# A change to a kernel

A Trainium2 kernel in raw Bass. Each change is traced through the code before it is run; then its result is given, and at the end why.

## The inputs

From the reference program:

~~~python
kernel_name = 'mk_vit_tower_d1_tok_img1024_r4_00c221'
~~~

The reference program's inputs, by name, type and shape:

~~~text
x: float32 [64, 3, 84, 84]
L0_tok_pixel_masks: float32 [4, 1, 168, 168]
L0_tok_conv_w: float32 [256, 3, 14, 14]
L0_tok_class_emb: float32 [256]
L0_tok_la_ln_q_g: float32 [256]
L0_tok_la_ln_q_b: float32 [256]
L0_tok_la_wq: float32 [256, 256]
L0_tok_la_ln_kv_g: float32 [256]
L0_tok_la_ln_kv_b: float32 [256]
L0_tok_la_wkv: float32 [256, 512]
L0_tok_la_proj_w: float32 [256, 256]
L0_tok_la_proj_b: float32 [256]
L0_tok_ga_ln_q_g: float32 [256]
L0_tok_ga_ln_q_b: float32 [256]
L0_tok_ga_wq: float32 [256, 256]
L0_tok_ga_ln_kv_g: float32 [256]
L0_tok_ga_ln_kv_b: float32 [256]
L0_tok_ga_wkv: float32 [256, 512]
L0_tok_ga_proj_w: float32 [256, 256]
L0_tok_ga_proj_b: float32 [256]
L0_tok_mod_w: float32 [256, 256]
L0_tok_mod_b: float32 [256]
L0_attn_Wq: float32 [2, 256, 256]
L0_attn_Wk: float32 [2, 256, 256]
L0_attn_Wv: float32 [2, 256, 256]
L0_attn_Wb: float32 [2, 256, 8]
L0_attn_Wo: float32 [2, 256, 256]
L0_attn_onorm_w: float32 [2, 32]
L0_attn_norm1_w: float32 [2, 256]
L0_attn_norm2_w: float32 [2, 256]
L0_attn_Wg: float32 [2, 256, 1408]
L0_attn_Wd: float32 [2, 704, 256]
L0_attn_final_norm_w: float32 [256]
L0_ffn_w_gate: float32 [704, 256]
L0_ffn_w_up: float32 [704, 256]
L0_ffn_w_down: float32 [256, 704]
~~~

## The kernel

This version passes the check below. Parts that the changes do not touch are left out, as marked.

~~~python
from contextlib import ExitStack
import concourse.bass as bass
from concourse import mybir
ALU = mybir.AluOpType
ACT = mybir.ActivationFunctionType
AX = mybir.AxisListType
F32 = mybir.dt.float32
I32 = mybir.dt.int32
P = 128
C = 256
CH = C // P
H = 8
DH = C // H
HP = P // DH
IMGS = 64
SLOTS = 5
NT = IMGS * SLOTS
NW = 4 * IMGS
NP_ = 9
HD = 5
KC, KP = 5, 118
GRP = 3 * P
LAYERS = 2
INTER = 704
FC = 6
HALVES = 2
NG = 20
PJ = 5
NB = NG // 2
EPS_LN, EPS_RMS = 1e-5, 1e-6
SCALE = C ** -0.5
(V_CLS, V_LQG, V_LQB, V_LKG, V_LKB, V_LPB, V_GQG, V_GQB, V_GKG, V_GKB, V_GPB, V_MB, V_N1, V_N2, V_FW,
 V_ON) = (0, 2, 4, 6, 8, 10, 12, 14, 16, 18, 20, 22, 24, 28, 32, 34)
NVEC = 36
T_KV, T_Q, T_PR, T_GQ, T_GKV, T_GP, T_MOD = 0, 1024, 1536, 2048, 2560, 3584, 4096
NTW = 4608
L_Q, L_K, L_VB, L_B, L_O, L_G, L_D = 0, 512, 1024, 1552, 1568, 2080, 4896
NLW = 6432
K_ID, K_BLK, K_AP, K_IC, K_LV, K_L0T = 0, 128, 256, 384, 416, 576
NK = 608
X_BANK, H_BANK = (4, 5, 0), (4, 0, 2)
LEVELS = 5
NBW = INTER // 16
ROUND_HALF = 1.5 * 2 ** 22
TIE_DOWN = 1.0 - 2.0 ** -22
def build(nc, xp, cw_d, vec_d, wt_d, wl_d, wf_d, cst_d, out):
    ctx = ExitStack()
    with ctx:
        def sb(name, shape, dt=F32):
            return ctx.enter_context(nc.sbuf_tensor(name, shape, dt))
        class Names:
            pass
        vec = sb("vec", [P, NVEC])
        cst = sb("cst", [P, NK])
        cwb = sb("cwb", [P, 2 * KC * C])
        cmean = sb("cmean", [KP, KC])
        wt = sb("wt", [P, NTW])
        wkvg = sb("wkvg", [P, CH, 2 * C])
        wl = sb("wl", [P, NLW])
        wf = sb("wf", [P, 6 * INTER])
        wguT = sb("wguT", [P, CH, 2 * INTER])
        wdT = sb("wdT", [P, FC, C])
        ones = sb("ones", [P, P])
        big = sb("big", [P, 6 * KC * GRP])
        pecT = sb("pecT", [P, CH, 18 * P])
        sq = sb("sq", [P, CH, 9 * P])
        xs = sb("xs", [KP, HALVES, KC, P])
        redT = sb("redT", [P, CH, NW])
        redc = sb("redc", [P, CH, P])
        redq = sb("redq", [P, CH, P])
        rsr = sb("rsr", [P, P])
        lnq = sb("lnq", [P, CH, P])
        q_sb = sb("q_sb", [P, HALVES, C])
        kvb = sb("kvb", [P, 2 * C])
        prod = sb("prod", [P, 2, C])
        sc = sb("sc", [P, HALVES, NP_, H])
        qkb = sb("qkb", [P, HALVES, H])
        rk = sb("rk", [P, HALVES, NP_])
        mx = sb("mx", [P, H])
        sm = sb("sm", [P, H])
        agg = sb("agg", [P, C])
        aggT = sb("aggT", [P, CH, P])
        locT = sb("locT", [P, CH, NW])
        clsv = sb("clsv", [P, 16])
        u = sb("u", [P, CH, H])
        gmx = sb("gmx", [P, CH, IMGS])
        gsum = sb("gsum", [P, CH, IMGS])
        gag = sb("gag", [P, CH, IMGS])
        hT0 = sb("hT0", [P, CH, NT])
        xT = sb("xT", [P, CH, NT])
        cw = cwb[0:KP, 0:KC * C].rearrange("p (k n) -> p k n", k=KC)
        cwc = cwb[0:KP, KC * C:].rearrange("p (k n) -> p k n", k=KC)
        hT = cwb[:, 0:640].rearrange("p (j n) -> p j n", j=CH)
        sqx = cwb[:, 640:1280].rearrange("p (j n) -> p j n", j=CH)
        sg = cwb[:, 1280:1920].rearrange("p (j n) -> p j n", j=CH)
        rs = cwb[:, 1920:1920 + NT]
        xg = big[0:KP, :].rearrange("p (g k n) -> p g k n", g=6, k=KC)
        apm = big[:, 0:NG * P].rearrange("p (g n) -> p g n", g=NG)
        ttc = big[:, NG * P:NG * (P + 32)].rearrange("p (g n) -> p g n", g=NG)
        qf = sq[:, :, :].rearrange("p a b -> p (a b)")
        ge = qf[:, 0:512].rearrange("p (j w t) -> p j w t", j=CH, w=4)
        rsg = qf[:, 512:512 + NW]
        wbx = qf[:, 768:1280].rearrange("p (c h d) -> p c h d", c=CH, h=H)
        ux = big[:, 4608:5120].rearrange("p (c h d) -> p c h d", c=CH, h=H)
        v_sb = big[:, 0:HALVES * NP_ * C].rearrange("p (a n c) -> p a n c", a=HALVES, n=NP_)
        lga = big[:, 10240:10752].rearrange("p (j n) -> p j n", j=CH)
        lga2 = big[:, 10880:11392].rearrange("p (j n) -> p j n", j=CH)
        oT = big[:, 10240:10880].rearrange("p (j n) -> p j n", j=CH)
        pf = pecT[:, :, :].rearrange("p a b -> p (a b)")
        skq = pf[:, 0:1280].rearrange("p (a j n) -> p a j n", a=2, j=CH)
        kqsq = pf[:, 1280:2560].rearrange("p (a j n) -> p a j n", a=2, j=CH)
        rkq = pf[:, 2560:3840].rearrange("p (a j n) -> p a j n", a=2, j=CH)
        bt = pf[:, 3840:4480].rearrange("p (j n) -> p j n", j=CH)
        sf = wf[:, :]
        kh = sf[:, 0:640].rearrange("p (j n) -> p j n", j=CH)
        kbq = sf[:, 640:1920].rearrange("p (a j n) -> p a j n", a=2, j=CH)
        act = sf[:, 1920:3840].rearrange("p (i n) -> p i n", i=FC)
        vf = wt[:, :]
        vs = vf[:, 0:640].rearrange("p (g n) -> p g n", g=NG)
        tb = vf[:, 640:660]
        bv = vf[:, 704:1344].rearrange("p (g n) -> p g n", g=NG)
        tc_ = vf[:, 1344:1984].rearrange("p (g n) -> p g n", g=NG)
        yc = vf[:, 1984:2624].rearrange("p (g n) -> p g n", g=NG)
        uc = vf[:, 2624:3264].rearrange("p (g n) -> p g n", g=NG)
        osb = vf[:, 3264:3904].rearrange("p (g n) -> p g n", g=NG)
        osq = vf[:, 3904:4544].rearrange("p (g n) -> p g n", g=NG)
        oss = sb("oss", [P, NG])
        h1 = sb("h1", [P, 3, C])
        xn = pf[:, 0:3 * C].rearrange("p (t n) -> p t n", t=3)
        stt = sb("stt", [P, 3, 6])
        mv = sb("mv", [P, 3, 2])
        rs3 = sb("rs3", [P, 3])
        xqT = pf[:, 3 * C:3 * C + CH * NT].rearrange("p (c n) -> p c n", c=CH)
        hh = big[:, 0:3 * INTER].rearrange("p (t n) -> p t n", t=3)
        sgu = big[:, 3 * INTER:4 * INTER]
        hqT = big[:, 3072:3072 + FC * NT].rearrange("p (i n) -> p i n", i=FC)
        qa = sb("qa", [P, 2, 48 * 16])
        qs = sb("qs", [P, 3, 48])
        ps = ctx.enter_context(nc.psum_tensor("ps", [P, 8, 512], F32))
        def bank32(b, r):
            return ps[r, b, 0:NT].rearrange("p (g n) -> p g n", n=32)
        def both(x, q):
            return x[32 * q:32 * q + 32, :, :].rearrange("p (a g) n -> p a (g n)", a=2)
        ident = cst[:, K_ID:K_ID + P]
        blk = cst[:, K_BLK:K_BLK + P]
        map_ = cst[:, K_AP:K_AP + P]
        ic = cst[:, K_IC:K_IC + 32]
        wkv = wt[:, T_KV:T_KV + 1024].rearrange("p (c n) -> p c n", c=CH)
        gwkv = wt[:, T_GKV:T_GKV + 1024].rearrange("p (c n) -> p c n", c=CH)
        def tw(at):
            return wt[:, at:at + 512].rearrange("p (c n) -> p c n", c=CH)
        def lw(at, n=C, c=CH):
            return wl[:, at:at + c * n].rearrange("p (c n) -> p c n", c=c)
        wvb = wl[:, L_VB:L_VB + 528].rearrange("p (c j n) -> p c j n", c=CH, j=2)
        wb = lw(L_B, H)
        wg = lw(L_G, 2 * INTER)
        wd = lw(L_D, C, FC)
        once = """sqsum vprod_low cw vecs consts tokw ffnw cwc wkvg ones conv copied squared xsum red_mm red mean_mm centered
            csq var_mm rstd lnq q_mm q kv_mm k_used v_kept stat_mm rk score softmax attn vprod agg aggr_t aggT
            proj_mm loc kvb_mm kvb cls_mm cls_c cls_v cls_n gq_mm u ga_mean ga_c ga_sq ga_var ga_rs ga_n ga_s ga_max
            ga_e ga_sum ga_gv ga_agg ga_proj h0 mod_mm x_mean x_c x_sq x_var x_rs wq wq_t wqT
            zeros fin_sq fin_ms fin_rs fin_y h1_t h1 stats rs3 xn xq xq_t xqT gu_mm gate hh hq hq_t hqT
            out_mm outs stored"""
        EACH = {
            "lwa": 16, "lwb": 16, "x": 4, "n_sq": 2, "n_ms": 2, "n_rs": 4, "h": 4, "k_mm": 1, "q2_mm": 1, "bt_mm": 1,
            "v_mm": 1, "silu": 10, "ss_mm": 2, "rkq": 4, "kq": 5, "wbx": 1, "ap_mm": 3, "ap": 3, "y_mm": 2 * (LEVELS - 1), "pairs": 8, "y": 2 * (LEVELS - 1),
            "z_mm": 2 * (LEVELS - 1), "t": 4 * LEVELS - 2, "u1_mm": 2, "u1": 1, "u1_two": 1, "r_mm": 2, "b2": 2, "u2_mm": 2, "u2": 1, "u2_two": 1,
            "o_mm": 1, "osq": 1, "oss": 1, "ors": 2, "on": 1, "o_t": 1, "oT": 3, "wo_mm": 2, "up_mm": FC, "sg": FC,
            "act": FC, "dn_mm": 2,
        }
        S = {n: ctx.enter_context(nc.semaphore("s_" + n)) for n in (*once.split(), *EACH)}
        s_x = [ctx.enter_context(nc.semaphore(f"s_patches{g}")) for g in range(6)]
        s_dq = ctx.enter_context(nc.semaphore("s_quant_step"))
        blk_ = ctx.enter_context(nc.Block())
        def load_layer(sp, l, what):
            if what == 0:
                sp.dma_start(wl[:, 0:L_G], wl_d[l, :, 0:L_G]).then_inc(S["lwa"], 16)
            else:
                sp.dma_start(wl[:, L_G:NLW], wl_d[l, :, L_G:NLW]).then_inc(S["lwb"], 16)
        @blk_.sync
        def _(sp):
            sp.dma_start(cw[:, :, :], cw_d).then_inc(S["cw"], 16)
            sp.dma_start(xg[:, 0], xp[0]).then_inc(s_x[0], 16)
            sp.dma_start(vec[:, :], vec_d).then_inc(S["vecs"], 16)
            sp.dma_start(cst[:, :], cst_d).then_inc(S["consts"], 16)
            sp.dma_start(xg[:, 1], xp[1]).then_inc(s_x[1], 16)
            sp.dma_start(wt[:, :], wt_d).then_inc(S["tokw"], 16)
            for g in range(2, 4):
                sp.dma_start(xg[:, g], xp[g]).then_inc(s_x[g], 16)
            sp.dma_start(wf[:, :], wf_d).then_inc(S["ffnw"], 16)
            for g in range(4, 6):
                sp.dma_start(xg[:, g], xp[g]).then_inc(s_x[g], 16)
            load_layer(sp, 0, 0)
            load_layer(sp, 0, 1)
            for l in range(1, LAYERS):
                sp.wait_ge(S["wo_mm"], EACH["wo_mm"] * (l - 1) + 2)
                load_layer(sp, l, 0)
                sp.wait_ge(S["dn_mm"], EACH["dn_mm"] * (l - 1) + 2)
                load_layer(sp, l, 1)
            o_v = out.rearrange("t s c -> s t c")
            for p in range(3):
                sp.wait_ge(S["outs"], p + 1)
                for a in range(2 if p < 2 else 1):
                    sp.dma_start(o_v[2 * p + a], h1[64 * a:64 * a + 64, p, :]).then_inc(S["stored"], 16)
            sp.wait_ge(S["stored"], 16 * SLOTS)
        @blk_.gpsimd
        def _(pool):
            nc.gpsimd.memset(ones[:, :], 1.0 / C).then_inc(S["ones"], 1)
            nc.gpsimd.memset(h1[:, 2, :], 0.0).then_inc(S["zeros"], 1)
            n = 0
            for g in range(6):
                pool.wait_ge(s_x[g], 16)
                hf = g // 3
                for a in range(3):
                    new = xg[:, g, :, a * P:(a + 1) * P]
                    if g % 3 == 0 and a == 0:
                        continue
                    old = xg[:, g, :, 0:P] if (g % 3 == 0 and a == 1) else xs[:, hf]
                    if n and not (g % 3 == 0 and a == 1):
                        pool.wait_ge(S["xsum"], n)
                    nc.gpsimd.tensor_tensor(xs[:, hf], old, new, ALU.add).then_inc(S["xsum"], 1)
                    n += 1
            for g in range(6):
                pool.wait_ge(S["squared"], 2 * g + 2)
                cols = slice(g % 3 * GRP, (g % 3 + 1) * GRP)
                nc.gpsimd.tensor_tensor(sq[:, 0, cols], sq[:, 0, cols], sq[:, 1, cols], ALU.add
                                        ).then_inc(S["sqsum"], 1)
            pool.wait_ge(S["attn"], 1)
            pool.wait_ge(S["v_kept"], 5)
            v0 = v_sb[:, 0].rearrange("p n (h d) -> p (n h) d", h=H)
            w0 = sc[:, 0].rearrange("p n h -> p (n h)").unsqueeze(2).broadcast_to([P, NP_ * H, DH])
            nc.gpsimd.tensor_tensor(v0, v0, w0, ALU.mult).then_inc(S["vprod"], 1)
            pool.wait_ge(S["attn"], 2)
            pool.wait_ge(S["v_kept"], 10)
            v1 = v_sb[:, 1, :, HD * DH:C].rearrange("p n (h d) -> p n h d", d=DH)
            w1 = sc[:, 1, :, HD:H].unsqueeze(3).broadcast_to([P, NP_, H - HD, DH])
            nc.gpsimd.tensor_tensor(v1, v1, w1, ALU.mult).then_inc(S["vprod"], 1)
            pool.wait_ge(S["wq_t"], 9)
            nc.gpsimd.memset(act[0:64, FC - 1, :], 0.0).then_inc(S["zeros"], 1)
            for l in range(LAYERS):
                pool.wait_ge(S["lwa"], EACH["lwa"] * l + 16)
                if l:
                    pool.wait_ge(S["bt_mm"], l)
                nc.gpsimd.tensor_copy(wbx[:, :, :, :].rearrange("p c h d -> p (c h) d"),
                                      wb.rearrange("p c h -> p (c h)").unsqueeze(2).broadcast_to([P, CH * H, DH])
                                      ).then_inc(S["wbx"], 1)
        def rsqrt(act_, out_, in_, sem, eps, scale=1.0, k=None, layer=None):
            nc.scalar.activation(out_, in_, ACT.Ln, bias=eps, scale=scale).then_inc(S[sem], 1)
            act_.wait_ge(S[sem], k if layer is None else EACH[sem] * layer + k)
            nc.scalar.activation(out_, out_, ACT.Exp, scale=-0.5).then_inc(S[sem], 1)
        @blk_.scalar
        def _(act_):
            nc.scalar.preload_act_table_set("natural_log_exp_and_others")
            def copy_group(g):
                for c in range(CH):
                    i = 2 * g + c
                    act_.wait_ge(S["conv"], i + 1)
                    nc.scalar.copy(pecT[:, c, g * GRP:(g + 1) * GRP], ps[:, i % 4, 0:GRP]).then_inc(S["copied"], 1)
            def square_group(g):
                if g == 3:
                    act_.wait_ge(S["stat_mm"], 1)
                for c in range(CH):
                    act_.wait_ge(S["copied"], 2 * g + c + 1)
                    nc.scalar.activation(sq[:, c, g % 3 * GRP:(g % 3 + 1) * GRP], pecT[:, c, g * GRP:(g + 1) * GRP],
                                         ACT.Square).then_inc(S["squared"], 1)
            copy_group(0)
            square_group(0)
            act_.wait_ge(S["cls_c"], 1)
            nc.scalar.activation(clsv[:, 2:4], clsv[:, 0:2], ACT.Square).then_inc(S["cls_v"], 1)
            copy_group(1)
            square_group(1)
            act_.wait_ge(S["cls_mm"], 2)
            rsqrt(act_, clsv[:, 4:5], ps[:, 7, 8:9], "cls_v", EPS_LN, k=2)
            act_.wait_ge(S["kvb_mm"], 1)
            nc.scalar.copy(kvb[:, :], ps[:, 6, :]).then_inc(S["kvb"], 1)
            copy_group(2)
            square_group(2)
            copy_group(3)
            square_group(3)
            def red_sq(hf):
                if hf:
                    act_.wait_ge(S["var_mm"], hf)
                act_.wait_ge(S["centered"], hf + 1)
                nc.scalar.activation(redq[:, :, :], redc[:, :, :], ACT.Square).then_inc(S["csq"], 1)
            def red_rs(hf):
                act_.wait_ge(S["var_mm"], hf + 1)
                if hf:
                    act_.wait_ge(S["lnq"], 4 * hf)
                rsqrt(act_, rsr[:, :], ps[:, 5, 128:256], "rstd", EPS_LN, k=2 * hf + 1)
            def q_copy(hf):
                act_.wait_ge(S["q_mm"], hf + 1)
                nc.scalar.copy(q_sb[:, hf, :], ps[:, 5, 256:512]).then_inc(S["q"], 1)
            def rk_half(hf):
                act_.wait_ge(S["stat_mm"], hf + 1)
                rsqrt(act_, rk[:, hf, :], ps[:, 7 - hf, 0:NP_], "rk", EPS_LN, k=2 * hf + 1)
            def keep_v(un):
                hf, uu = divmod(un, 5)
                n = min(2, NP_ - 2 * uu)
                act_.wait_ge(S["kv_mm"], un + 1)
                nc.scalar.copy(v_sb[:, hf, 2 * uu:2 * uu + n, :],
                               ps[:, 2 + un % 2, 0:n * C].rearrange("p (n c) -> p n c", n=n)
                               ).then_inc(S["v_kept"], 1)
            def weights_out(first, end):
                for i in range(first, end):
                    act_.wait_ge(S["wq_t"], i + 1)
                    b = 4 + i % 2
                    if i < 6:
                        nt = min(4, 11 * 2 - 4 * i)
                        dst = wguT[:, :, :].rearrange("p c (i n) -> p i c n", i=11)[:, 2 * i:2 * i + nt // 2]
                        nc.scalar.copy(dst, ps[:, b, 0:nt * P].rearrange("p (i c n) -> p i c n", c=2, n=P)
                                       ).then_inc(S["wqT"], 1)
                    elif i < 8:
                        k0 = 2 * (i - 6)
                        nc.scalar.copy(wdT[:, k0:k0 + 2, :],
                                       ps[:, b, :].rearrange("p (k n) -> p k n", k=2)).then_inc(S["wqT"], 1)
                    else:
                        nc.scalar.copy(wdT[:, 4, :], ps[:, b, 0:C]).then_inc(S["wqT"], 1)
                        nc.scalar.copy(wdT[0:64, 5, :], ps[0:64, b, C:2 * C]).then_inc(S["wqT"], 1)
            red_sq(0)
            red_rs(0)
            copy_group(4)
            square_group(4)
            q_copy(0)
            copy_group(5)
            square_group(5)
            rk_half(0)
            red_sq(1)
            keep_v(0)
            red_rs(1)
            keep_v(1)
            q_copy(1)
            for un in range(2, 5):
                keep_v(un)
            rk_half(1)
            act_.wait_ge(S["softmax"], 3)
            nc.scalar.activation(sc[:, 0], sc[:, 0], ACT.Exp, scale=SCALE).then_inc(S["score"], 1)
            for un in range(5, 10):
                keep_v(un)
            act_.wait_ge(S["softmax"], 8)
            nc.scalar.activation(sc[:, 1], sc[:, 1], ACT.Exp, scale=SCALE).then_inc(S["score"], 1)
            act_.wait_ge(S["ga_c"], 1)
            nc.scalar.activation(lga2[:, :, :], lga[:, :, :], ACT.Square).then_inc(S["ga_sq"], 1)
            act_.wait_ge(S["ga_var"], 1)
            rsqrt(act_, rsg, ps[:, 1, 0:NW], "ga_rs", EPS_LN, k=1)
            act_.wait_ge(S["ga_max"], 2)
            nc.scalar.activation(ge[:, :, :, :], ge[:, :, :, :], ACT.Exp, scale=SCALE).then_inc(S["ga_e"], 1)
            weights_out(0, 6)
            act_.wait_ge(S["x_c"], 1)
            nc.scalar.activation(sqx[:, :, :], xT[:, :, :], ACT.Square).then_inc(S["x_sq"], 1)
            weights_out(6, 9)
            act_.wait_ge(S["x_var"], 1)
            rsqrt(act_, rs[:, :], ps[:, 1, 0:NT], "x_rs", EPS_LN, k=1)
            def norm(l, half):
                act_.wait_ge(S["x"], EACH["x"] * l + 2 + 2 * half)
                nc.scalar.activation(sqx[:, :, :], xT[:, :, :], ACT.Square).then_inc(S["n_sq"], 1)
                act_.wait_ge(S["n_ms"], EACH["n_ms"] * l + half + 1)
                rsqrt(act_, rs[:, :], ps[:, 0, 0:NT], "n_rs", EPS_RMS, k=2 * half + 1, layer=l)
# ... lines 358 to 422 left out
            def x_across(p):
                n = P if p < 2 else 64
                act_.wait_ge(S["xq_t"], p + 1)
                nc.scalar.copy(xqT[:, :, P * p:P * p + n],
                               ps[:, X_BANK[p], 0:2 * n].rearrange("p (c n) -> p c n", c=2)).then_inc(S["xqT"], 1)
            def gate(p):
                n = P if p < 2 else 64
                act_.wait_ge(S["gu_mm"], p + 1)
                if p:
                    act_.wait_ge(S["hh"], p)
                b = 4 * (p % 2)
                nc.scalar.activation(sgu[0:n, :].rearrange("p (a n) -> p a n", a=2), ps[0:n, b:b + 2, 0:352],
                                     ACT.Silu).then_inc(S["gate"], 1)
            def h_across(p):
                n = P if p < 2 else 64
                b = H_BANK[p]
                act_.wait_ge(S["hq_t"], p + 1)
                nc.scalar.copy(hqT[:, 0:4, P * p:P * p + n],
                               ps[:, b, 0:4 * n].rearrange("p (k n) -> p k n", k=4)).then_inc(S["hqT"], 1)
                nc.scalar.copy(hqT[:, 4, P * p:P * p + n], ps[:, b + 1, 0:n]).then_inc(S["hqT"], 1)
                nc.scalar.copy(hqT[0:64, 5, P * p:P * p + n], ps[0:64, b + 1, n:2 * n]).then_inc(S["hqT"], 1)
# ... lines 444 to 453 left out
        def _(dve):
            v = nc.vector
            steps = [0]
            def step(ins):
                steps[0] += 1
                ins.then_inc(s_dq, 1)
                dve.wait_ge(s_dq, steps[0])
            def quant_scale(src, k=0):
                p, nb = src.shape[0], src.shape[1] // 16
                am, scl, ri = (qs[0:p, 3 * k + i, 0:nb] for i in range(3))
                step(v.tensor_reduce(am, src.rearrange("p (b n) -> p b n", n=16), AX.X, ALU.max,
                                     apply_absolute_value=True))
                step(v.tensor_scalar(scl, am, 1.0 / 6.0, 1e-12, ALU.mult, ALU.max))
                step(v.reciprocal(ri, scl))
                step(v.tensor_scalar(ri, ri, TIE_DOWN, None, ALU.mult))
            def quant_step(src, k=0):
                p, nb = src.shape[0], src.shape[1] // 16
                r, m = (qa[0:p, 2 * k + i, 0:16 * nb] for i in range(2))
                step(v.tensor_tensor(r.rearrange("p (b n) -> p b n", n=16), src.rearrange("p (b n) -> p b n", n=16),
                                     qs[0:p, 3 * k + 2, 0:nb].unsqueeze(2).broadcast_to([p, nb, 16]), ALU.mult))
                step(v.tensor_scalar(m.bitcast(I32), r.bitcast(I32), 0x7F800000, None, ALU.bitwise_and))
                step(v.tensor_scalar(m, m, 1.0, ROUND_HALF, ALU.max, ALU.mult))
            def quant_round(src, done, k=0):
                p, nb = src.shape[0], src.shape[1] // 16
                r, m = (qa[0:p, 2 * k + i, 0:16 * nb] for i in range(2))
                step(v.tensor_tensor(r, r, m, ALU.add))
                step(v.tensor_tensor(r, r, m, ALU.subtract))
                v.tensor_tensor(src.rearrange("p (b n) -> p b n", n=16), r.rearrange("p (b n) -> p b n", n=16),
                                qs[0:p, 3 * k + 1, 0:nb].unsqueeze(2).broadcast_to([p, nb, 16]), ALU.mult
                                ).then_inc(S[done], 1)
                dve.wait_ge(S[done], quantized.setdefault(done, 0) + 1)
                quantized[done] += 1
            def quantize(src, done):
                quant_scale(src)
                quant_step(src)
                quant_round(src, done)
            def weights(piece, part):
                src = wf[:, piece * INTER:(piece + 1) * INTER]
                if part == 0:
                    if piece == 0:
                        dve.wait_ge(S["ffnw"], 16)
                    quant_scale(src)
                elif part == 1:
                    quant_step(src)
                else:
                    quant_round(src, "wq")
# ... lines 500 to 504 left out
            dve.wait_ge(S["cwc"], 2)
            v.tensor_tensor(cwc[:, :, :], cw[:, :, :], cmean[:, :].unsqueeze(2).broadcast_to([KP, KC, C]),
                            ALU.subtract).then_inc(S["cwc"], 1)
            dve.wait_ge(S["tokw"], 16)
# ... lines 509 to 531 left out
            def red_a(hf):
                cols = slice(hf * P, (hf + 1) * P)
                dve.wait_ge(S["red_mm"], hf + 1)
                v.tensor_scalar(redT[:, :, cols], ps[:, 4, 0:C].rearrange("p (c n) -> p c n", c=2), 1.0 / NP_, None,
                                ALU.mult).then_inc(S["red"], 1)
            def red_b(hf):
                cols = slice(hf * P, (hf + 1) * P)
                dve.wait_ge(S["mean_mm"], hf + 1)
                dve.wait_ge(S["red"], hf + 1)
                v.tensor_tensor(redc[:, :, :], redT[:, :, cols],
                                ps[:, 5, 0:P].unsqueeze(1).broadcast_to([P, CH, P]), ALU.subtract
                                ).then_inc(S["centered"], 1)
            def red_c(hf):
                dve.wait_ge(S["rstd"], 2 * hf + 2)
                dve.wait_ge(S["centered"], hf + 1)
                if hf:
                    dve.wait_ge(S["q_mm"], hf)
                for c in range(CH):
                    v.scalar_tensor_tensor(lnq[:, c, :], redc[:, c, :], vec[:, V_LQG + c:V_LQG + c + 1], rsr[:, :],
                                           ALU.mult, ALU.mult).then_inc(S["lnq"], 1)
                dve.wait_ge(S["lnq"], 4 * hf + 2)
                for c in range(CH):
                    v.tensor_scalar(lnq[:, c, :], lnq[:, c, :], vec[:, V_LQB + c:V_LQB + c + 1], None,
                                    ALU.add).then_inc(S["lnq"], 1)
            ku = [0]
            def k_signal(ins):
                ku[0] += 1
                ins.then_inc(S["k_used"], 1)
            def scores_bias(hf):
                dve.wait_ge(S["q"], hf + 1)
                dve.wait_ge(S["kvb"], 1)
                if ku[0]:
                    dve.wait_ge(S["k_used"], ku[0])
                else:
                    dve.wait_ge(S["u"], 3)
                k_signal(v.tensor_tensor(prod[:, 0, :], q_sb[:, hf, :], kvb[:, 0:C], ALU.mult))
                dve.wait_ge(S["k_used"], ku[0])
                k_signal(v.tensor_reduce(qkb[:, hf, :], prod[:, 0, :].rearrange("p (h d) -> p h d", h=H), AX.X,
                                         ALU.add))
            def scores(un):
                hf, uu = divmod(un, 5)
                n = min(2, NP_ - 2 * uu)
                dve.wait_ge(S["kv_mm"], un + 1)
                dve.wait_ge(S["k_used"], ku[0])
                v.tensor_tensor(prod[:, 0:n, :], ps[:, un % 2, 0:n * C].rearrange("p (n c) -> p n c", n=n),
                                q_sb[:, hf, :].unsqueeze(1).broadcast_to([P, n, C]), ALU.mult
                                ).then_inc(S["k_used"], 1)
                ku[0] += 1
                dve.wait_ge(S["k_used"], ku[0])
                k_signal(v.tensor_reduce(sc[:, hf, 2 * uu:2 * uu + n, :].rearrange("p n h -> p (n h)"),
                                         prod[:, 0:n, :].rearrange("p n (h d) -> p (n h) d", h=H), AX.X, ALU.add))
            def softmax_a(hf):
                def nh(x):
                    return x.unsqueeze(1).broadcast_to([P, NP_, H])
# ... lines 586 to 598 left out
                def nh(x):
                    return x.unsqueeze(1).broadcast_to([P, NP_, H])
# ... lines 601 to 628 left out
            def local(hf):
                dve.wait_ge(S["aggr_t"], hf + 1)
                if hf:
                    dve.wait_ge(S["proj_mm"], hf)
                v.tensor_copy(aggT[:, :, :], ps[:, 4, 0:C].rearrange("p (c n) -> p c n", c=2)).then_inc(S["aggT"], 1)
                dve.wait_ge(S["proj_mm"], hf + 1)
                cols = slice(hf * P, (hf + 1) * P)
                for c in range(CH):
                    v.scalar_tensor_tensor(locT[:, c, cols], ps[:, 5, c * P:(c + 1) * P],
                                           vec[:, V_LPB + c:V_LPB + c + 1], redT[:, c, cols], ALU.add, ALU.add
                                           ).then_inc(S["loc"], 1)
# ... lines 640 to 735 left out
            def normed(l, half, at):
                dve.wait_ge(S["n_rs"], EACH["n_rs"] * l + 2 * half + 2)
                dve.wait_ge(S["x"], EACH["x"] * l + 2 + 2 * half)
                for c in range(CH):
                    w = vec[:, at + 2 * l + c:at + 2 * l + c + 1]
                    v.scalar_tensor_tensor(hT[:, c, :], xT[:, c, :], w, rs[:, :], ALU.mult, ALU.mult
                                           ).then_inc(S["h"], 1)
            def layer(l):
# ... lines 744 to 755 left out
                def pairs(b):
                    g = slice(NB * b, NB * (b + 1))
                    m = cst[:, K_L0T:K_L0T + 32].bitcast(I32)
                    dve.wait_ge(S["ap"], EACH["ap"] * l + 2 + b)
                    for q in range(4):
                        r = slice(32 * q, 32 * q + 32)
                        v.copy_predicated(ttc[r, g, :], m[r, :].unsqueeze(1).broadcast_to([32, NB, 32]),
                                          apm[r, g, 32 * (q % 2):32 * (q % 2) + 32]).then_inc(S["pairs"], 1)
                    dve.wait_ge(S["pairs"], EACH["pairs"] * l + 4 * b + 4)
                    v.transpose(tc_[:, g, :].rearrange("p g n -> p (g n)"),
                                ttc[:, g, :].rearrange("p g n -> p (g n)")).then_inc(S["t"], 1)
# ... lines 767 to 777 left out
                for lev in range(1, LEVELS):
                    m = cst[:, K_LV + 32 * lev:K_LV + 32 * lev + 32].bitcast(I32)
                    for b in range(2):
                        g = slice(NB * b, NB * (b + 1))
# ... lines 782 to 836 left out
            for p in range(3):
                dve.wait_ge(S["stats"], p + 1)
                v.bn_aggr(mv[:, p, :], stt[:, p, :]).then_inc(S["stats"], 1)
            dve.wait_ge(S["rs3"], 2)
            dve.wait_ge(S["stats"], 6)
            for p in range(3):
                v.tensor_scalar(xn[:, p, :], h1[:, p, :], mv[:, p, 0:1], rs3[:, p:p + 1], ALU.subtract, ALU.mult
                                ).then_inc(S["xn"], 1)
            dve.wait_ge(S["xn"], 3)
            for p in range(3):
                quantize(xn[:, p, :], "xq")
            for p in range(3):
                n = P if p < 2 else 64
                dve.wait_ge(S["gate"], p + 1)
                b = 4 * (p % 2)
                v.tensor_tensor(hh[0:n, p, :].rearrange("p (a n) -> p a n", a=2),
                                sgu[0:n, :].rearrange("p (a n) -> p a n", a=2), ps[0:n, b + 2:b + 4, 0:352],
                                ALU.mult).then_inc(S["hh"], 1)
                dve.wait_ge(S["hh"], p + 1)
                quantize(hh[0:n, p, :], "hq")
            for p in range(3):
                n = P if p < 2 else 64
                dve.wait_ge(S["out_mm"], p + 1)
                v.tensor_tensor(h1[0:n, p, :], h1[0:n, p, :], ps[0:n, 6 + p % 2, 0:C], ALU.add
                                ).then_inc(S["outs"], 1)
        @blk_.tensor
        def _(pe):
            mm = nc.tensor.matmul
            def norm_sum(out_, src, weights):
                for c in range(CH):
                    last = mm(out_, weights, src[:, c], start=(c == 0), stop=(c == CH - 1))
                return last
            def conv(g):
                pe.wait_ge(s_x[g], 16)
                for c in range(CH):
                    i = 2 * g + c
                    if i >= 4:
                        pe.wait_ge(S["copied"], i - 3)
                    for k in range(KC):
                        last = mm(ps[:, i % 4, 0:GRP], cwc[:, k, c * P:(c + 1) * P], xg[:, g, k, :],
                                  start=(k == 0), stop=(k == KC - 1))
                    last.then_inc(S["conv"], 1)
            def red(hf):
                pe.wait_ge(S["xsum"], 8 * hf + 8)
                if hf:
                    pe.wait_ge(S["red"], hf)
                for c in range(CH):
                    for k in range(KC):
                        last = mm(ps[:, 4, c * P:(c + 1) * P], cw[:, k, c * P:(c + 1) * P], xs[:, hf, k, :],
                                  start=(k == 0), stop=(k == KC - 1))
                last.then_inc(S["red_mm"], 1)
            def red_mean(hf):
                pe.wait_ge(S["red"], hf + 1)
                if hf:
                    pe.wait_ge(S["q"], hf)
                norm_sum(ps[:, 5, 0:P], redT[:, :, hf * P:(hf + 1) * P], ones[:, :]).then_inc(S["mean_mm"], 1)
            def red_var(hf):
                pe.wait_ge(S["csq"], hf + 1)
                norm_sum(ps[:, 5, P:2 * P], redq[:, :, :], ones[:, :]).then_inc(S["var_mm"], 1)
            def query(hf):
                pe.wait_ge(S["lnq"], 4 * hf + 4)
                for c in range(CH):
                    last = mm(ps[:, 5, C:2 * C], lnq[:, c, :], tw(T_Q)[:, c, :], start=(c == 0), stop=(c == CH - 1))
                last.then_inc(S["q_mm"], 1)
            def stat(hf):
                pe.wait_ge(S["sqsum"], 3 * hf + 3)
                for t in range(NP_):
                    last = mm(ps[:, 7 - hf, t:t + 1], sq[:, 0, t * P:(t + 1) * P], ones[:, 0:1],
                              start=True, stop=True)
                last.then_inc(S["stat_mm"], 1)
            def kv(un):
                hf, uu = divmod(un, 5)
                n = min(2, NP_ - 2 * uu)
                if un >= 2:
                    pe.wait_ge(S["k_used"], K_AT[un - 2])
                    pe.wait_ge(S["v_kept"], un - 1)
                for w in range(2):
                    for t in range(n):
                        i = NP_ * hf + 2 * uu + t
                        for c in range(CH):
                            last = mm(ps[:, 2 * w + un % 2, t * C:(t + 1) * C], pecT[:, c, i * P:(i + 1) * P],
                                      wkvg[:, c, w * C:(w + 1) * C], start=(c == 0), stop=(c == CH - 1))
                last.then_inc(S["kv_mm"], 1)
            K_AT = [2 + 2 * (un + 1) + (4 if un >= 5 else 0) for un in range(10)]
            pe.wait_ge(S["cwc"], 3)
            conv(0)
            pe.wait_ge(S["ones"], 1)
            pe.wait_ge(S["vecs"], 16)
            norm_sum(ps[:, 7, 0:1], vec[:, V_CLS:V_CLS + 2].unsqueeze(2), ones[:, :]).then_inc(S["cls_mm"], 1)
            conv(1)
            pe.wait_ge(S["cls_v"], 1)
            norm_sum(ps[:, 7, 8:9], clsv[:, 2:4].unsqueeze(2), ones[:, :]).then_inc(S["cls_mm"], 1)
            pe.wait_ge(S["tokw"], 16)
            for c in range(CH):
                last = mm(ps[:, 6, :], vec[:, V_LKB + c:V_LKB + c + 1].broadcast_to([P, P]), wkv[:, c, :],
                          start=(c == 0), stop=(c == CH - 1))
            last.then_inc(S["kvb_mm"], 1)
            conv(2)
            pe.wait_ge(S["cls_n"], 3)
            pe.wait_ge(S["kvb"], 1)
            for c in range(CH):
                last = mm(ps[:, 6, 0:C], clsv[:, 6 + c:7 + c].broadcast_to([P, P]), tw(T_GQ)[:, c, :],
                          start=(c == 0), stop=(c == CH - 1))
            last.then_inc(S["gq_mm"], 1)
            conv(3)
            pe.wait_ge(S["cls_v"], 3)
            pe.wait_ge(S["cls_c"], 1)
            red(0)
            stat(0)
            red_mean(0)
            conv(4)
            red_var(0)
            conv(5)
            query(0)
            red(1)
            pe.wait_ge(S["wkvg"], 2)
            pe.wait_ge(S["copied"], 12)
            kv(0)
            kv(1)
            red_mean(1)
            kv(2)
            red_var(1)
            kv(3)
            query(1)
            pe.wait_ge(S["u"], 2)
            stat(1)
            for un in range(4, 10):
                kv(un)
            def to_channels(hf):
                pe.wait_ge(S["agg"], 3 * hf + 3)
                if hf:
                    pe.wait_ge(S["aggT"], hf)
                else:
                    pe.wait_ge(S["red"], 2)
                for c in range(CH):
                    last = nc.tensor.transpose(ps[:, 4, c * P:(c + 1) * P], agg[:, c * P:(c + 1) * P], ident)
                last.then_inc(S["aggr_t"], 1)
            def project(hf):
                pe.wait_ge(S["aggT"], hf + 1)
                if hf:
                    pe.wait_ge(S["loc"], 2 * hf)
                else:
                    pe.wait_ge(S["q"], 2)
                for j in range(CH):
                    for c in range(CH):
                        last = mm(ps[:, 5, j * P:(j + 1) * P], tw(T_PR)[:, c, j * P:(j + 1) * P], aggT[:, c, :],
                                  start=(c == 0), stop=(c == CH - 1))
                last.then_inc(S["proj_mm"], 1)
            def weights_across(first, end):
                for i in range(first, end):
                    b = 4 + i % 2
                    if i >= 2:
                        pe.wait_ge(S["wqT"], i - 1)
                    if i < 6:
                        for k in range(min(4, 22 - 4 * i)):
                            r, c = 2 * i + k // 2, k % 2
                            last = nc.tensor.transpose(ps[:, b, k * P:(k + 1) * P], wf[:, r * C + c * P:r * C + c * P + P],
                                                       ident)
                    else:
                        for k in range(4):
                            kk, nn = 2 * (i - 6) + k // 2, k % 2
                            at = 4 * INTER + nn * INTER + kk * P
                            w = min(P, INTER - kk * P)
                            last = nc.tensor.transpose(ps[0:w, b, k * P:(k + 1) * P], wf[:, at:at + w], ident)
                    last.then_inc(S["wq_t"], 1)
            to_channels(0)
            project(0)
            to_channels(1)
            project(1)
            pe.wait_ge(S["loc"], 4)
            pe.wait_ge(S["k_used"], K_AT[8])
            norm_sum(ps[:, 0, 0:NW], locT[:, :, :], ones[:, :]).then_inc(S["ga_mean"], 1)
            pe.wait_ge(S["k_used"], K_AT[9])
            pe.wait_ge(S["v_kept"], 10)
            pe.wait_ge(S["ga_sq"], 1)
            norm_sum(ps[:, 1, 0:NW], lga2[:, :, :], ones[:, :]).then_inc(S["ga_var"], 1)
            pe.wait_ge(S["rk"], 4)
            for j in range(CH):
                for c in range(CH):
                    last = mm(ps[:, 6, j * NW:(j + 1) * NW], tw(T_MOD)[:, c, j * P:(j + 1) * P], locT[:, c, :],
                              start=(c == 0), stop=(c == CH - 1))
            last.then_inc(S["mod_mm"], 1)
            pe.wait_ge(S["ga_n"], 4)
            pe.wait_ge(S["u"], 4)
            for j in range(CH):
                for c in range(CH):
                    last = mm(ps[:, 2, j * NW:(j + 1) * NW],
                              ux[:, c, HP * j:HP * (j + 1), :].rearrange("p h d -> p (h d)"), lga[:, c, :],
                              start=(c == 0), stop=(c == CH - 1))
            last.then_inc(S["ga_s"], 1)
            for j in range(CH):
                for c in range(CH):
                    last = mm(ps[:, 3, j * NW:(j + 1) * NW], gwkv[:, c, C + j * P:C + (j + 1) * P], lga[:, c, :],
                              start=(c == 0), stop=(c == CH - 1))
            last.then_inc(S["ga_gv"], 1)
            pe.wait_ge(S["wq"], 6)
            pe.wait_ge(S["aggT"], 2)
            pe.wait_ge(S["loc"], 4)
            weights_across(0, 6)
            pe.wait_ge(S["ga_agg"], 3)
            for j in range(CH):
                for c in range(CH):
                    last = mm(ps[:, 7, j * IMGS:(j + 1) * IMGS], tw(T_GP)[:, c, j * P:(j + 1) * P], gag[:, c, :],
                              start=(c == 0), stop=(c == CH - 1))
            last.then_inc(S["ga_proj"], 1)
            pe.wait_ge(S["h0"], 4)
            norm_sum(ps[:, 0, 0:NT], hT0[:, :, :], ones[:, :]).then_inc(S["x_mean"], 1)
            weights_across(6, 9)
            pe.wait_ge(S["x_sq"], 1)
            norm_sum(ps[:, 1, 0:NT], sqx[:, :, :], ones[:, :]).then_inc(S["x_var"], 1)
            pe.wait_ge(S["wqT"], 10)
            pe.wait_ge(S["x_rs"], 1)
            def norm(l, half):
                pe.wait_ge(S["n_sq"], EACH["n_sq"] * l + half + 1)
                norm_sum(ps[:, 0, 0:NT], sqx[:, :, :], ones[:, :]).then_inc(S["n_ms"], 1)
            def keep_clock(bank, n):
                for _ in range(n):
                    mm(ps[:, bank, 0:NT], ones[:, :], cst[:, 0:NT], start=True, stop=True)
            def project_to(bank, w, j):
                for c in range(CH):
                    last = mm(ps[:, bank, 0:NT], w(c, j), hT[:, c, :], start=(c == 0), stop=(c == CH - 1))
                return last
            def layer(l):
                pe.wait_ge(S["lwa"], 16 * l + 16)
                pe.wait_ge(S["consts"], 16)
                if l:
                    pe.wait_ge(S["x"], EACH["x"] * l + 2)
                norm(l, 0)
                pe.wait_ge(S["x"], EACH["x"] * l + 2)
                keep_clock(7, 4)
                pe.wait_ge(S["h"], EACH["h"] * l + 2)
                for at, b, name in ((L_K, 1, "k_mm"), (L_Q, 3, "q2_mm")):
                    for j in range(CH):
                        last = project_to(b + j, lambda c, j: lw(at)[:, c, j * P:(j + 1) * P], j)
                    last.then_inc(S[name], 1)
                pe.wait_ge(S["wbx"], EACH["wbx"] * l + 1)
                for j in range(CH):
                    last = project_to(5 + j, lambda c, j: wbx[:, c, HP * j:HP * (j + 1), :].rearrange(
                        "p h d -> p (h d)"), j)
                last.then_inc(S["bt_mm"], 1)
                pe.wait_ge(S["n_rs"], EACH["n_rs"] * l + 2)
                for bank, at, p in ((7, 0, 0), (0, 0, 1)):
                    for c in range(CH):
                        last = mm(ps[:, bank, at:at + 264], hT[:, c, P * p:P * p + P],
                                  wvb[:, c].rearrange("p j n -> p (j n)"), start=(c == 0), stop=(c == CH - 1))
                for a in range(2):
                    for c in range(CH):
                        last = mm(ps[64 * a:64 * a + 64, 7, 264:396], hT[:, c, NW:NT], wvb[:, c, a, :],
                                  start=(c == 0), stop=(c == CH - 1))
                last.then_inc(S["v_mm"], 1)
                for a in range(2):
                    pe.wait_ge(S["silu"], EACH["silu"] * l + a + 3)
                    for j in range(CH):
                        last = mm(ps[:, 1 + 2 * a + j, 0:NT], blk, kqsq[:, a, j, :], start=True, stop=True)
                    last.then_inc(S["ss_mm"], 1)
                pe.wait_ge(S["silu"], EACH["silu"] * l + 5)
                keep_clock(5, 5)
                pe.wait_ge(S["kq"], EACH["kq"] * l + 4)
                pe.wait_ge(S["silu"], EACH["silu"] * l + 10)
                for pj in range(PJ):
                    if pj == 4:
                        pe.wait_ge(S["ap"], EACH["ap"] * l + 1)
                    for a in range(2):
                        sq_, j = (2 * (pj // 2) + a, pj % 2) if pj < 4 else (4, a)
                        for h in range(HP):
                            r = slice(DH * h, DH * h + DH)
                            at = slice(IMGS * sq_, IMGS * sq_ + IMGS)
                            last = mm(ps[64 * a:64 * a + 64, 4 * (pj // 2 % 2) + h, P * (pj % 2):P * (pj % 2) + P],
                                      kh[r, j, at], kbq[r, :, j, at], start=True, stop=True)
                    if pj != 0 and pj != 2:
                        last.then_inc(S["ap_mm"], 1)
                for lev in range(1, LEVELS):
                    for b in range(2):
                        pe.wait_ge(S["t"], EACH["t"] * l + (b + 1 if lev == 1 else 2 + 2 * (2 * (lev - 2) + b + 1)))
                        for q in range(4):
                            for k in range(NB):
                                r = slice(32 * q, 32 * q + 32)
                                own = slice(32 * (q % 2), 32 * (q % 2) + 32)
                                last = mm(ps[r, 4 + b, 32 * k:32 * k + 32], apm[r, NB * b + k, own],
                                          tc_[r, NB * b + k, :], start=True, stop=True)
                        last.then_inc(S["y_mm"], 1)
                    for b in range(2):
                        pe.wait_ge(S["y"], EACH["y"] * l + 2 * (lev - 1) + b + 1)
                        for q in range(4):
                            for k in range(NB):
                                r = slice(32 * q, 32 * q + 32)
                                last = mm(ps[r, 6 + b, 32 * k:32 * k + 32], ttc[r, NB * b + k, :],
                                          yc[r, NB * b + k, :], start=True, stop=True)
                        last.then_inc(S["z_mm"], 1)
                def solve(q, rhs):
                    r = slice(32 * q, 32 * q + 32)
                    for g in range(NG):
                        last = mm(ps[r, 4 + g // NB, 32 * (g % NB):32 * (g % NB) + 32], ttc[r, g, :], rhs[r, g, :],
                                  start=True, stop=True)
                    return last
                pe.wait_ge(S["t"], EACH["t"] * (l + 1))
                for a in range(2):
                    solve(2 * a, bv).then_inc(S["u1_mm"], 1)
                for a in range(2):
                    pe.wait_ge(S["u1_two" if a else "u1"], l + 1)
                    for g in range(NG):
                        last = mm(ps[64 * a + 32:64 * a + 64, 6 + g // NB, 32 * (g % NB):32 * (g % NB) + 32],
                                  apm[64 * a:64 * a + 32, g, 32:64], uc[64 * a:64 * a + 32, g, :],
                                  start=True, stop=True)
                    last.then_inc(S["r_mm"], 1)
                for a in range(2):
                    pe.wait_ge(S["b2"], EACH["b2"] * l + a + 1)
                    solve(2 * a + 1, bv).then_inc(S["u2_mm"], 1)
                pe.wait_ge(S["b2"], EACH["b2"] * l + 2)
                for a in range(2):
                    pe.wait_ge(S["u2_two" if a else "u2"], l + 1)
                    r = slice(64 * a, 64 * a + 64)
                    for g in range(NG):
                        last = mm(ps[r, 6 + g // NB, 32 * (g % NB):32 * (g % NB) + 32], apm[r, g, 64:P], uc[r, g, :],
                                  start=True, stop=True)
                last.then_inc(S["o_mm"], 1)
                keep_clock(5, 5)
                pe.wait_ge(S["on"], EACH["on"] * l + 1)
                for pj in range(PJ):
                    o_ = ps[:, 1, P * pj:P * pj + P] if pj < 4 else ps[:, 2, 0:P]
                    last = nc.tensor.transpose(o_, osb[:, 4 * pj:4 * pj + 4, :].rearrange("p g n -> p (g n)"), ident)
                last.then_inc(S["o_t"], 1)
                keep_clock(5, 2)
                pe.wait_ge(S["oT"], EACH["oT"] * l + 3)
                for j in range(CH):
                    for c in range(CH):
                        last = mm(ps[:, 3 + j, 0:NT], lw(L_O)[:, c, j * P:(j + 1) * P], oT[:, c, :],
                                  start=(c == 0), stop=(c == CH - 1))
                    last.then_inc(S["wo_mm"], 1)
                keep_clock(5, 2)
                norm(l, 1)
# ... lines 1168 to 1254 left out
def kernel(**inputs):
# ... lines 1256 to 1258 left out
    def a(name):
        return np.asarray(inputs[name])
    def rows(w, chunks):
        return w.reshape(chunks, P, -1).transpose(1, 0, 2).reshape(P, -1)
    x = a("x").reshape(IMGS, 3, 2, 3, 14, 2, 3, 14).transpose(1, 4, 7, 2, 3, 6, 5, 0).reshape(588, 6, GRP)
    xp = np.zeros((KC * KP, 6, GRP), np.float32)
    xp[:588] = x
    xp = xp.reshape(KC, KP, 6, GRP).transpose(2, 1, 0, 3)
    cw = np.zeros((KC * KP, C), np.float32)
    cw[:588] = a("L0_tok_conv_w").reshape(C, 588).T
    cw = cw.reshape(KC, KP, C).transpose(1, 0, 2)
    def vector(w):
        return w.reshape(CH, P).T
# ... lines 1272 to 1277 left out
    cols += [np.tile(a("L0_attn_onorm_w")[l], HP)[:, None] for l in range(LAYERS)]
# ... lines 1279 to 1289 left out
    f = "L0_ffn_"
    wf = np.concatenate([rows(np.concatenate([a(f + "w_gate"), a(f + "w_up")], 0), 11), rows(a(f + "w_down"), CH)], 1)
    arrays = {"in_patches": xp, "in_conv": cw, "in_vectors": vec, "in_tok": wt, "in_layers": wl, "in_ffn": wf,
              "in_constants": constants()}
    nc = bacc.Bacc("TRN2", target_bir_lowering=False, num_devices=1)
    args = []
    for name, arr in arrays.items():
        arrays[name] = np.ascontiguousarray(arr)
        args.append(nc.dram_tensor(name, arr.shape, F32, kind="ExternalInput").ap())
    out = nc.dram_tensor("out", (IMGS, SLOTS, C), F32, kind="ExternalOutput").ap()
# ... lines 1300 to 1303 left out
~~~

## The check

Each version is built for the chip and then run in the instruction-level simulator with its race detector on. The run must end, and the outputs must be finite and agree with the reference within bounds. A version can fail by a data race, a semaphore race, a deadlock, NaN or inf, wrong values, a read of memory that it has not written, or a refusal by the build. The simulator fills memory that was never written with NaN and refuses most reads of bytes that still belong to an earlier tile.

## Change 1, to the kernel above

~~~diff
--- before.py
+++ after.py
@@ -18,7 +18,7 @@
 NW = 4 * IMGS
 NP_ = 9
 HD = 5
-KC, KP = 5, 118
+KC, KP = 5, 120
 GRP = 3 * P
 LAYERS = 2
 INTER = 704
@@ -182,14 +182,13 @@
             sp.dma_start(cw[:, :, :], cw_d).then_inc(S["cw"], 16)
             sp.dma_start(xg[:, 0], xp[0]).then_inc(s_x[0], 16)
             sp.dma_start(vec[:, :], vec_d).then_inc(S["vecs"], 16)
-            sp.dma_start(cst[:, :], cst_d).then_inc(S["consts"], 16)
             sp.dma_start(xg[:, 1], xp[1]).then_inc(s_x[1], 16)
             sp.dma_start(wt[:, :], wt_d).then_inc(S["tokw"], 16)
-            for g in range(2, 4):
+            sp.dma_start(xg[:, 2], xp[2]).then_inc(s_x[2], 16)
+            sp.dma_start(wf[:, :], wf_d).then_inc(S["ffnw"], 16)
+            for g in range(3, 6):
                 sp.dma_start(xg[:, g], xp[g]).then_inc(s_x[g], 16)
-            sp.dma_start(wf[:, :], wf_d).then_inc(S["ffnw"], 16)
-            for g in range(4, 6):
-                sp.dma_start(xg[:, g], xp[g]).then_inc(s_x[g], 16)
+            sp.dma_start(cst[:, :], cst_d).then_inc(S["consts"], 16)
             load_layer(sp, 0, 0)
             load_layer(sp, 0, 1)
             for l in range(1, LAYERS):
@@ -999,6 +998,7 @@
                             w = min(P, INTER - kk * P)
                             last = nc.tensor.transpose(ps[0:w, b, k * P:(k + 1) * P], wf[:, at:at + w], ident)
                     last.then_inc(S["wq_t"], 1)
+            pe.wait_ge(S["consts"], 16)
             to_channels(0)
             project(0)
             to_channels(1)
~~~

### Trace

1. The diff, hunk by hunk.
 - `KC, KP = 5, 118` becomes `5, 120`. It touches `cmean`, `xs`, the views `cw`, `cwc`, `xg`, and the host arrays `xp` and `cw`.
 - The sync queue: the load of `cst` moves from fourth place to just before `load_layer(sp, 0, 0)`, and `wf` moves from after `xg` group 3 to after group 2. Semaphores: `consts`, `ffnw`, `s_x[2..5]`.
 - PE: `pe.wait_ge(S["consts"], 16)` is added before `to_channels(0)`.

2. Host shapes. `xp = np.zeros((KC * KP, 6, GRP))` now has 600 rows. `xp[:588] = x` fills 588 and leaves 12 zero rows. The reshape `(5, 120, 6, 384)` with transpose `(2, 1, 0, 3)` gives `(6, 120, 5, 384)`, so `xp[0]` is [120, 5, 384], equal to `xg[:, 0]`. `cw` is 600 x 256, reshaped to [120, 5, 256], equal to the device `cw`. Row r = 120k + p is split identically in both, so contraction partners still match, and the 12 padding rows add 0 * 0. In the centered copy, a zero weight row minus its mean should stay zero, and the patch side is zero there in any case. Values are preserved.

3. Are any of the two new partitions, 118 and 119, left unwritten? `cw` and each `xg` group are loaded over all 120. `xs[:, hf]` is written by pool over all KP before `red` reads it: `old` for a == 1 is `xg[:, g, :, 0:P]`, also loaded. `cwc` is written by DVE over `[KP, KC, C]` from `cw` and `cmean`. The code producing `cmean` is left out; the visible broadcast `[KP, KC, C]` uses the symbol. K = 120 on PE is within 128 and starts at partition 0.

4. Space: `cwb` is [P, 2560] and `big` is [P, 11520], both with fixed width. `cmean` and `xs` change only in partition count. Bytes per partition do not grow.

5. Do rows 118 and 119 of `big` and `cwb` meet later aliases too early? `v_sb` overlays `big`. Its first writer, `keep_v(0)`, waits `kv_mm` 1. PE issues `kv(0)` after `conv(5)` and `red(1)`, and `red(1)` waits `xsum` 16, the last pool read of `xg`. PE matmuls complete in program order by the Trainium skill's TensorE page. The same semaphores cover 120 rows. `hT` and `sqx` over `cwb` come far later, after `h0` and `x_c`. Closed by these waits.

6. DMA splitting. The DMA page picks the largest k up to 16 dividing the slowest dim: 118 gave 2, 120 gives 15. Completion still totals 16, and every `s_x[g]`, `cw` and `consts` wait asks for the full 16. Each semaphore has one DMA, so no partial counts from another transfer can satisfy it.

7. Moved `wf`. Consumers wait `ffnw` 16 (`if piece == 0: dve.wait_ge(S["ffnw"], 16)`). The views over `wf` (`kh`, `act`) are written later; the pool memset of `act` waits `wq_t` 9, after PE has read the quantized weights. Queue position matters to none of these.

8. Moved `cst`. Can the new wait block? The sync body has no wait before the `cst` start; its first is `wo_mm` in the l = 1 load. So `consts` reaches 16 without help from PE. No cycle arises, even if a left-out DVE line also waits on it.

9. Who reads `cst`, and after what? PE, in the printed lines: `ident` in `to_channels`, `weights_across`, the `osb` transposes; `blk`; `keep_clock`. All follow the new wait in PE order. Earlier PE work (`conv`, `red`, `stat`, `query`, `kv`, class products) uses `ones`, `vec`, `wt`, `cw`, none of `cst`.

10. Could DVE read the masks before arrival? `pairs(b)` reads `K_L0T` after `ap`, which depends on PE layer matmuls. `local(0)` waits `aggr_t` 1, issued by PE after `consts`, and DVE reaches the layer later. So a chain consts -> PE -> aggr_t -> DVE orders them. ACT's printed lines read no `cst`. Left-out DVE lines 509-531, 586-598, 601-628, 640-735 and the softmax bodies cannot be seen; the DVE lines of the token stage as printed have no evident use for the identity, block or mask constants.

11. Placement: the new line has the same indentation as `to_channels(0)`, thus runs once, after the definition of `weights_across`. In `layer`, the old consts wait remains, now already met.

12. Weighing. The riskiest access is the `ident` read in `to_channels(0)` with a late `cst` load, closed by the added wait of 16; mask reads on DVE follow through `aggr_t`. The padding is zero on both sides. The forecast is a pass, with a small remainder for an early `cst` reader in unseen lines.

Verdict before the run: it passes the check (chance of passing: 92 in 100).

### Result

The version passed the check. It also gave the right result on a Trainium2 chip.

## Why change 1 passed

A near version failed with a data race:

~~~text
RaceCondition: Single-core race (core 0)
READ(cst) without proper synchronization with prior op WRITE(cst) that updates s_consts to 16, but this READ only waited on s_consts >= 0. The prior op is SDMA packets on HWDGE queue of SP (qSPDynamicHW) engines 0,1,2,3,4,5,6,7,8,9,10,11,12,13,14,15 (#10 on engine 0).
Prior Instruction I-62 :  SP DMACopy out=[dt.float32@cst_set:[[608, 128], [1, 608]]] in=[dt.float32@in_constants_set:[[608, 128], [1, 608]]] queue=qSPDynamicHW mode=Copy oob_is_err=True cce_op=AluOpType.bypass single_packet=False ant_dge_precooked=True  update:S[s_consts]+=16
[cut]
~~~

From that version to this one:

~~~diff
--- before.py
+++ after.py
@@ -999,4 +999,5 @@
                             last = nc.tensor.transpose(ps[0:w, b, k * P:(k + 1) * P], wf[:, at:at + w], ident)
                     last.then_inc(S["wq_t"], 1)
+            pe.wait_ge(S["consts"], 16)
             to_channels(0)
             project(0)
~~~

The weak place is the first read of `cst` on PE: `to_channels(0)` passes `ident`, a view of `cst`, to `nc.tensor.transpose`. Change 1 starts the `cst` load after `wt`, `wf` and all six patch groups, so no earlier PE wait covers it. `pe.wait_ge(S["consts"], 16)` stands just before `to_channels(0)`. The semaphore has one DMA, and the DMA skill page says the full 16 means all data landed. The other wait on `consts` that is printed is in `layer`, too late for the transposes.

The near version lacks only that line. Its message reports a READ of `cst` that "only waited on s_consts >= 0" against I-62, the SP load. It does not name the reader; likely it is the `ident` transpose.

In the kernel before the change the same transposes had no such wait in print. Likely `pe.wait_ge(S["tokw"], 16)` protected them: `wt` was loaded after `cst` on the same queue, both over 128 partitions and so on 16 engines, and the DMA skill page says each engine's increment lands after its earlier writes. With `cst` behind `wt` that cover is gone. Later `cst` reads on PE follow the new wait in order, and the printed DVE mask read in `pairs` follows PE work through `ap`. Patch and weight arrays are both zero-padded from 588 to 600 rows.

The trace in hindsight. The forecast was right. Steps 8 and 9 decided it: the load cannot be blocked, and every printed PE read of `cst` comes after the new wait. Step 3 is false in "`old` for a == 1 is `xg[:, g, :, 0:P]`": that holds only for g % 3 == 0 (groups 0 and 3); in the other groups `old` is `xs[:, hf]`. The conclusion stands, since `xs` is by then written. The trace did not say what had covered `ident` before the move, which likely was the `tokw` wait. Steps 3 and 10 rested partly on left-out lines, for `cmean` and for possible early readers of `cst`; the pass settles that the check found no fault there.

To carry over. When a load is moved later on a DMA queue, look for readers that had no wait of their own and were covered by the wait on a load issued after it, and check that each now follows a full wait on the moved load's own semaphore.
